# A change to a kernel

A Trainium2 kernel in Tile for eight cores. Each change is traced through the code before it is run; then its result is given, and at the end why.

## The inputs

From the reference program:

~~~python
kernel_name = 'mk_adaln_d1_jaxref_r8_bd6605'
~~~

The reference program's inputs, by name, type and shape, before any split over the cores:

~~~text
L0_attn_x: bfloat16 [1, 1024, 512]
L0_attn_in_proj_w: bfloat16 [18560, 512]
L0_attn_conv_w: bfloat16 [10240, 1, 4]
L0_attn_conv_b: bfloat16 [10240]
L0_attn_dt_bias: bfloat16 [128]
L0_attn_A_log: bfloat16 [128]
L0_attn_D: bfloat16 [128]
L0_attn_norm_w: bfloat16 [8192]
L0_attn_out_proj_w: bfloat16 [512, 8192]
L0_ffn_weight: bfloat16 [512, 512]
L0_ffn_bias: bfloat16 [512]
L0_c: bfloat16 [1, 512]
L0_wmod: bfloat16 [512, 3072]
~~~

## The kernel

This version passes the check below.

~~~python
from concourse import mybir
import concourse.bass as bass
BF = mybir.dt.bfloat16
F32 = mybir.dt.float32
ALU = mybir.AluOpType
AF = mybir.ActivationFunctionType
S = 1024
HID = 512
NCH = 8
CL = 128
HPC = 16
GROUPS = [list(range(8))]
PE_CONV = (6, 7, 8, 9)
G0 = 5
PE_CONV1 = (7,)
def input_shard_spec():
    ax = ("core_a", "core_b", "hbm")
    return {
        "L0_attn_dt_bias": (ax,),
        "L0_attn_A_log": (ax,),
        "L0_attn_D": (ax,),
        "L0_attn_norm_w": (ax,),
        "L0_attn_out_proj_w": (None, ax),
        "L0_wmod": (None, ax),
    }
def kernel(tc, ins, outs):
    nc = tc.nc
    out = outs[0]
    x = ins["L0_attn_x"]
    w_in = ins["L0_attn_in_proj_w"]
    conv_w = ins["L0_attn_conv_w"]
    conv_b = ins["L0_attn_conv_b"]
    w_out = ins["L0_attn_out_proj_w"]
    wmod = ins["L0_wmod"]
    V, A, P, T, SY = nc.vector, nc.scalar, nc.gpsimd, nc.tensor, nc.sync
    ACT_ENG, DVE_ENG = mybir.EngineType.Activation, mybir.EngineType.DVE
    pid = nc.partition_id()
    with (
        tc.sbuf_pool(name="const", bufs=1) as cp,
        tc.sbuf_pool(name="work", bufs=2) as wp,
        tc.psum_pool(name="ps", bufs=2) as pp,
    ):
        def after(inst, first):
            tc.add_manual_dep(inst.ins, first.ins.name, mybir.DependencyInfo(mybir.DependencyClass.Sync, mybir.DependencyReason.DATA), reason="load behind the gather")
        xo = cp.tile([128, HID], BF, name="xo")
        SY.dma_start(out=xo[:], in_=x[0, bass.ds(pid * 128, 128), :])
        cT = cp.tile([128, 4], BF, name="cT")
        A.dma_start(out=cT[:], in_=ins["L0_c"].rearrange("o (k p) -> p (o k)", p=128))
        wm = cp.tile([128, 4, 384], BF, name="wm")
        A.dma_start(out=wm[:], in_=wmod.rearrange("(k p) c -> p k c", p=128))
        wraw = cp.tile([128, 18, HID], BF, name="wraw")
        wdt = cp.tile([16, HID], BF, name="wdt")
        SY.dma_start(out=wraw[:, 0, :], in_=w_in[bass.ds(pid * 128 + 16384, 128), :])
        SY.dma_start(out=wraw[:, 1, :], in_=w_in[bass.ds(pid * 128 + 17408, 128), :])
        SY.dma_start(out=wdt[:], in_=w_in[bass.ds(pid * 16 + 18432, 16), :])
        for i in range(2):
            SY.dma_start(out=wraw[:, 2 + 4 * i:6 + 4 * i, :], in_=w_in[bass.ds(pid * 1024 + (8192 + 512 * i), 512), :].rearrange("(t p) d -> p t d", p=128))
        ident = cp.tile([128, 128], BF, name="ident")
        P.memset(ident[:], 1.0)
        P.affine_select(out=ident[:], in_=ident[:], pattern=[[1, 128]], compare_op=ALU.is_equal, fill=0.0, base=0, channel_multiplier=-1)
        mhalf = cp.tile([128, 8], F32, name="mhalf")
        V.memset(mhalf[:], -0.5)
        epst = cp.tile([128, 1], F32, name="epst")
        V.memset(epst[:], 1e-5)
        ones = cp.tile([128, 128], BF, name="ones")
        V.memset(ones[:], 1.0)
        A.preload_act_table_set("natural_log_exp_and_others")
        cw = cp.tile([128, 10, 4], BF, name="cw")
        cb = cp.tile([128, 10], BF, name="cb")
        dtb = cp.tile([128, HPC], BF, name="dtb")
        alog = cp.tile([128, HPC], BF, name="alog")
        P.dma_start(out=cw[:, 0:1, :], in_=conv_w[bass.ds(pid * 128 + 8192, 128), :, :].rearrange("p a k -> p a k"))
        P.dma_start(out=cw[:, 1:2, :], in_=conv_w[bass.ds(pid * 128 + 9216, 128), :, :].rearrange("p a k -> p a k"))
        P.dma_start(out=cw[:, 2:10, :], in_=conv_w[bass.ds(pid * 1024, 1024), :, :].rearrange("(t p) a k -> p t (a k)", p=128))
        SY.dma_start(out=dtb[:], in_=ins["L0_attn_dt_bias"][:].unsqueeze(0).broadcast_to([128, HPC]))
        SY.dma_start(out=alog[:], in_=ins["L0_attn_A_log"][:].unsqueeze(0).broadcast_to([128, HPC]))
        tri = cp.tile([128, 128], BF, name="tri")
        P.memset(tri[:], 1.0)
        P.affine_select(out=tri[:], in_=tri[:], pattern=[[1, 128]], compare_op=ALU.is_ge, fill=0.0, base=0, channel_multiplier=-1)
        ut = cp.tile([128, 128], BF, name="ut")
        P.memset(ut[:], 1.0)
        P.affine_select(out=ut[:], in_=ut[:], pattern=[[-1, 128]], compare_op=ALU.is_gt, fill=0.0, base=0, channel_multiplier=1)
        halo = cp.tile([128, 10, 4], BF, name="halo")
        P.memset(halo[:], 0.0)
        wT = cp.tile([128, 4, 18, 128], BF, name="wT")
        hT = cp.tile([128, NCH, 4, CL], BF, name="hT")
        modv = cp.tile([128, 8, 3], F32, name="modv")
        mod = modv[:].rearrange("p r c -> p (r c)")
        evac = [0]
        def w_tile(t, tag="tp", dve=False):
            tp = pp.tile([128, 512], BF, name="tp", tag=tag)
            for k in range(4):
                T.transpose(tp[:, k * 128:(k + 1) * 128], wraw[:, t, k * 128:(k + 1) * 128], ident[:])
            evac[0] += 1
            if dve or evac[0] % 2:
                V.tensor_copy(wT[:, :, t, :], tp[:].rearrange("p (k e) -> p k e", k=4))
            else:
                A.copy(wT[:, :, t, :], tp[:].rearrange("p (k e) -> p k e", k=4))
        with tc.manual_schedule(engines={ACT_ENG, DVE_ENG, mybir.EngineType.SP, mybir.EngineType.PE, mybir.EngineType.Pool}):
            st1 = cp.tile([128, 6], F32, name="st1")
            mv1 = cp.tile([128, 2], F32, name="mv1")
            V.bn_stats(st1[:], xo[:])
            V.bn_aggr(mv1[:], st1[:])
            ce = cp.tile([128, 4], F32, name="ce")
            A.activation(ce[:], cT[:], AF.Exp, scale=-1.0)
            lnv = cp.tile([128, 1], F32, name="lnv")
            A.activation(lnv[:], mv1[:, 1:2], AF.Ln, bias=epst[:])
            rs1 = cp.tile([128, 1], F32, name="rs1")
            A.activation(rs1[:], lnv[:], AF.Exp, scale=-0.5)
            csf = cp.tile([128, 4], F32, name="csf")
            V.tensor_scalar(ce[:], ce[:], 1.0, None, ALU.add)
            V.reciprocal(ce[:], ce[:])
            V.tensor_tensor(csf[:], cT[:], ce[:], ALU.mult)
            cs = cp.tile([128, 4, 2], BF, name="cs")
            V.tensor_copy(cs[:, :, 0], csf[:])
            V.tensor_tensor(cs[:, :, 1], csf[:], cs[:, :, 0], ALU.subtract)
            xn1 = cp.tile([128, HID], BF, name="xn1")
            V.tensor_scalar(xn1[:], xo[:], mv1[:, 0:1], rs1[:], ALU.subtract, ALU.mult)
            with tc.collective(replica_groups=GROUPS, shared_outs=[hT[:], modv[:]], sems=2) as cc:
                tp = pp.tile([128, 512], BF, name="tp", tag="tp")
                for k in range(4):
                    T.transpose(tp[:, k * 128:(k + 1) * 128], xn1[:, k * 128:(k + 1) * 128], ident[:])
                hs = cp.tile([128, 4, CL], BF, name="hs")
                hcopy = V.tensor_copy(hs[:].rearrange("p k t -> p (k t)"), tp[:])
                inc = cc.remote_dma_broadcast_einops(hT[:], hs[:], remote_sem=cc.sems[1], repeat="R p k t -> S p R k t")
                cc.wait_inc(cc.sems[1], inc, acquire=[hT[:]])
                mps = pp.tile([128, 3, 2], F32, name="mps", tag="yp")
                for v in range(3):
                    for k in range(4):
                        T.matmul(mps[:, v, :], lhsT=wm[:, k, v * 128:(v + 1) * 128], rhs=cs[:, k, :], start=(k == 0), stop=(k == 3))
                mown = cp.tile([128, 3], F32, name="mown")
                V.tensor_reduce(mown[:], mps[:], axis=mybir.AxisListType.X, op=ALU.add)
                inc = cc.remote_dma_broadcast_einops(modv[:], mown[:], remote_sem=cc.sems[0], repeat="R p v -> S p R v")
                cc.wait_inc(cc.sems[0], inc, acquire=[modv[:]])
            cwf = cp.tile([128, 10, 4], F32, name="cwf")
            P.tensor_copy(cwf[:], cw[:])
            dgw = cp.tile([128, len(PE_CONV), 4, 128], BF, name="dgw")
            for n, t in enumerate(PE_CONV):
                for q in range(4):
                    P.tensor_scalar(dgw[:, n, q, :], ident[:], cwf[:, t, q:q + 1], None, ALU.mult)
            after(SY.dma_start(out=cb[:, 0:1], in_=conv_b[bass.ds(pid * 128 + 8192, 128)].rearrange("(p a) -> p a", a=1)), hcopy)
            SY.dma_start(out=cb[:, 1:2], in_=conv_b[bass.ds(pid * 128 + 9216, 128)].rearrange("(p a) -> p a", a=1))
            SY.dma_start(out=cb[:, 2:10], in_=conv_b[bass.ds(pid * 1024, 1024)].rearrange("(t p) -> p t", p=128))
            dd = cp.tile([128, 8], BF, name="dd")
            dv = ins["L0_attn_D"][:].rearrange("(t two) -> two t", two=2)
            for i in range(2):
                after(SY.dma_start(out=dd[i * 64:(i + 1) * 64, :], in_=dv[i:i + 1, :].broadcast_to([64, 8])), hcopy)
            woraw = cp.tile([128, 4, 1024], BF, name="woraw")
            after(SY.dma_start(out=woraw[:], in_=w_out.rearrange("(t p) i -> p t i", p=128)), hcopy)
            nw = cp.tile([128, 8], BF, name="nw")
            after(SY.dma_start(out=nw[:], in_=ins["L0_attn_norm_w"][:].rearrange("(t p) -> p t", p=128)), hcopy)
            for i in range(2):
                after(SY.dma_start(out=wraw[:, 10 + 4 * i:14 + 4 * i, :], in_=w_in[bass.ds(pid * 1024 + 512 * i, 512), :].rearrange("(t p) d -> p t d", p=128)), hcopy)
            wfraw = cp.tile([128, 4, HID], BF, name="wfraw")
            after(SY.dma_start(out=wfraw[:], in_=ins["L0_ffn_weight"].rearrange("(t p) i -> p t i", p=128)), hcopy)
            fbias = cp.tile([128, 4], BF, name="fbias")
            after(SY.dma_start(out=fbias[:], in_=ins["L0_ffn_bias"][:].rearrange("(t p) -> p t", p=128)), hcopy)
            xown = [cp.tile([16 * G0, HID], BF, name="xown0"), cp.tile([128 - 16 * G0, HID], BF, name="xown1")]
            for z in range(NCH):
                g_, zz = (0, z) if z < G0 else (1, z - G0)
                after(SY.dma_start(out=xown[g_][16 * zz:16 * zz + 16, :], in_=x[0, bass.ds(pid * 16 + 128 * z, 16), :]), hcopy)
            for t in range(2):
                w_tile(t)
            wdT = cp.tile([128, 4, 16], BF, name="wdT")
            tp = pp.tile([128, 512], BF, name="tp", tag="tp")
            for k in range(4):
                T.transpose(tp[:, k * 16:(k + 1) * 16], wdt[:, k * 128:(k + 1) * 128], ident[0:16, 0:16])
            V.tensor_copy(wdT[:].rearrange("p k c -> p (k c)"), tp[:, 0:64])
            eal = cp.tile([128, HPC], F32, name="eal")
            for t in range(2, 10):
                w_tile(t, ("dp", "tp")[t % 2])
                if t == 3:
                    A.activation(eal[:], alog[:], AF.Exp)
            V.tensor_scalar(mod[:, 4:8], mod[:, 4:8], 1.0, None, ALU.add)
            for k in range(4):
                V.tensor_scalar(hT[:, 0:4, k, :], hT[:, 0:4, k, :], mod[:, 4 + k:5 + k], mod[:, k:k + 1], ALU.mult, ALU.add)
            for k in range(4):
                if k < 2:
                    mod_done = V.tensor_scalar(hT[:, 4:8, k, :], hT[:, 4:8, k, :], mod[:, 4 + k:5 + k], mod[:, k:k + 1], ALU.mult, ALU.add)
                else:
                    A.activation(hT[:, 4:8, k, :], hT[:, 4:8, k, :], AF.Identity, scale=mod[:, 4 + k:5 + k], bias=mod[:, k:k + 1])
            dps = pp.tile([128, NCH, HPC], F32, name="dps", tag="yp")
            for z in range(NCH):
                for k in range(4):
                    T.matmul(dps[:, z, :], lhsT=hT[:, z, k, :], rhs=wdT[:, k, :], start=(k == 0), stop=(k == 3))
            zt = cp.tile([128, NCH, HPC], F32, name="zt")
            V.tensor_tensor(zt[:], dps[:], dtb[:].unsqueeze(1).broadcast_to([128, NCH, HPC]), ALU.add)
            za = cp.tile([128, NCH, HPC], F32, name="za")
            A.activation(za[:], zt[:], AF.Abs)
            A.activation(za[:], za[:], AF.Exp, scale=-1.0)
            A.activation(za[:], za[:], AF.Ln, bias=1.0)
            dt = cp.tile([128, NCH, HPC], F32, name="dt")
            V.scalar_tensor_tensor(dt[:], zt[:], 0.0, za[:], ALU.max, ALU.add)
            V.tensor_scalar(dt[:], dt[:], 100.0, 0.0, ALU.min, ALU.max)
            av = cp.tile([128, NCH, HPC], BF, name="av")
            V.scalar_tensor_tensor(av[:], dt[:], -1.0, eal[:].unsqueeze(1).broadcast_to([128, NCH, HPC]), ALU.mult, ALU.mult)
        dec = cp.tile([128, 3, NCH, HPC], F32, name="dec")
        cbf = cp.tile([128, 10], F32, name="cbf")
        xs = cp.tile([128, 10, S], BF, name="xs")
        sg = cp.tile([128, 8, S], BF, name="sg")
        def in_proj_mm(t, hf):
            ps = pp.tile([128, 4, CL], F32, name="ips", tag="ip")
            for k in range(4):
                T.matmul(ps[:], lhsT=wT[:, k, t, :], rhs=hT[:, 4 * hf:4 * hf + 4, k, :], start=(k == 0), stop=(k == 3))
            return ps[:].rearrange("p a b -> p (a b)")
        def gate(j, hf, ps):
            A.activation(sg[:, j, hf * 512:(hf + 1) * 512], ps, AF.Silu)
        def conv_u(t, hf, ps):
            u = wp.tile([128, 516], BF, name="u", bufs=6)
            V.tensor_copy(u[:, 0:4], halo[:, t, :])
            A.copy(u[:, 4:516], ps)
            if hf == 0:
                V.tensor_copy(halo[:, t, :], u[:, 512:516])
            return u
        def conv_dve(t, u):
            pr = wp.tile([128, 4, 512], BF, name="pr", bufs=1)
            for q in range(4):
                V.tensor_scalar(pr[:, q, :], u[:, 1 + q:513 + q], cwf[:, t, q:q + 1], None, ALU.mult)
            V.tensor_tensor(pr[:, 0:2, :], pr[:, 0:2, :], pr[:, 2:4, :], ALU.add)
            co = wp.tile([128, 512], BF, name="co", bufs=6)
            V.tensor_tensor(co[:], pr[:, 0, :], pr[:, 1, :], ALU.add)
            return co
        def conv_pe(t, u, tag):
            ps = pp.tile([128, 512], F32, name="cps", tag=tag)
            for q in range(4):
                T.matmul(ps[:], lhsT=dgw[:, PE_CONV.index(t), q, :], rhs=u[:, 1 + q:513 + q], start=(q == 0), stop=(q == 3))
            return ps
        def conv_silu(t, hf, co):
            A.activation(xs[:, t, hf * 512:(hf + 1) * 512], co[:], AF.Silu, bias=cbf[:, t:t + 1])
        ems, ras, sv = {}, {}, {z: {} for z in range(NCH)}
        def RA(z):
            ra = wp.tile([128, HPC, 128], BF, name="ra", bufs=3)
            P.tensor_tensor(ra[:], av[:, z, :].unsqueeze(2).broadcast_to([128, HPC, 128]), tri[:].unsqueeze(1).broadcast_to([128, HPC, 128]), ALU.mult)
            ras[z] = ra
        def DF(z):
            em = wp.tile([128, HPC, 128], BF, name="em", bufs=4)
            for q in range(4):
                dp = pp.tile([128, 512], F32, name="dp", tag="dp")
                T.matmul(dp[:], lhsT=ut[:], rhs=ras[z][:, q * 4:(q + 1) * 4, :].rearrange("p h l -> p (h l)"), start=True, stop=True)
                A.activation(em[:, q * 4:(q + 1) * 4, :].rearrange("p h l -> p (h l)"), dp[:], AF.Exp)
            ems[z] = em
        def tok(z):
            return slice(z * 128, (z + 1) * 128)
        def TR(z):
            xdt = wp.tile([128, HPC, 64], BF, name="xdt")
            for q in range(2):
                tp = pp.tile([128, 512], BF, name="tp", tag="tp")
                for i in range(4):
                    T.transpose(tp[:, i * 128:(i + 1) * 128], xs[:, 2 + 4 * q + i, tok(z)], ident[:])
                V.tensor_tensor(xdt[:, 8 * q:8 * q + 8, :], tp[:].rearrange("p (h c) -> p h c", h=8), dt[:, z, 8 * q:8 * q + 8].unsqueeze(2).broadcast_to([128, 8, 64]), ALU.mult)
            sv[z]["xdt"] = xdt
            if z < NCH - 1:
                tp = pp.tile([128, 512], BF, name="tp", tag="tp")
                T.transpose(tp[:, 0:128], xs[:, 0, tok(z)], ident[:])
                btok = wp.tile([128, 128], BF, name="btok")
                V.tensor_copy(btok[:], tp[:, 0:128])
                xdec = wp.tile([128, HPC, 64], BF, name="xdec")
                P.tensor_tensor(xdec[:], xdt[:], dec[:, 0, z, :].unsqueeze(2).broadcast_to([128, HPC, 64]), ALU.mult)
                sv[z].update(btok=btok, xdec=xdec)
        def CBM(z):
            em = ems[z]
            cbp = pp.tile([128, 128], F32, name="cbp", tag="tp")
            T.matmul(cbp[:], lhsT=xs[:, 0, tok(z)], rhs=xs[:, 1, tok(z)], start=True, stop=True)
            cbm = wp.tile([128, 128], BF, name="cbm")
            V.tensor_tensor(cbm[:], cbp[:], tri[:], ALU.mult)
            V.tensor_tensor(em[:], em[:], cbm[:].unsqueeze(1).broadcast_to([128, HPC, 128]), ALU.mult)
        def YO(z):
            st_prev = sv[z - 1]["st"]
            tl = wp.tile([128, HPC, 64], BF, name="tl")
            for q in range(2):
                yo = pp.tile([128, 512], F32, name="dp", tag="dp")
                T.matmul(yo[:], lhsT=xs[:, 1, tok(z)], rhs=st_prev[:, q * 512:(q + 1) * 512], start=True, stop=True)
                V.tensor_tensor(tl[:, 8 * q:8 * q + 8, :], yo[:].rearrange("p (h c) -> p h c", h=8), dec[:, 1, z, 8 * q:8 * q + 8].unsqueeze(2).broadcast_to([128, 8, 64]), ALU.mult)
            sv[z]["tl"] = tl
        def STD(z):
            if 0 < z < NCH - 1:
                std = wp.tile([128, HPC, 64], F32, name="std", bufs=1)
                P.tensor_tensor(std[:], sv[z - 1]["st"][:].rearrange("p (h c) -> p h c", h=HPC), dec[:, 2, z, :].unsqueeze(2).broadcast_to([128, HPC, 64]), ALU.mult)
                sv[z]["std"] = std
        def SP(z):
            if z == NCH - 1:
                return
            st = wp.tile([128, 1024], BF, name="st")
            for q in range(2):
                sp = pp.tile([128, 512], F32, name="dp", tag="dp")
                T.matmul(sp[:], lhsT=sv[z]["btok"][:], rhs=sv[z]["xdec"][:, 8 * q:8 * q + 8, :].rearrange("p h c -> p (h c)"), start=True, stop=True)
                if z > 0:
                    V.tensor_tensor(st[:, q * 512:(q + 1) * 512], sv[z]["std"][:, 8 * q:8 * q + 8, :].rearrange("p h c -> p (h c)"), sp[:], ALU.add)
                else:
                    V.tensor_copy(st[:, q * 512:(q + 1) * 512], sp[:])
            sv[z]["st"] = st
        def C(z):
            em, xdt, tl = ems[z], sv[z]["xdt"], sv[z].get("tl")
            g = wp.tile([128, 8, 128], BF, name="g")
            yps = [pp.tile([128, 4, 128], F32, name="yp", tag="yp") for q in range(2)]
            for q in range(2):
                for i in range(4):
                    T.matmul(yps[q][:, i, :], lhsT=diagD[:, 4 * q + i, :], rhs=xs[:, 2 + 4 * q + i, tok(z)], start=(i == 0), stop=False)
            if tl is not None:
                for j in range(8):
                    T.matmul(yps[j // 4][:, j % 4, :], lhsT=tl[:, 2 * j:2 * j + 2, :].rearrange("p h c -> p (h c)"), rhs=ident[:], start=False, stop=False)
            for q in range(2):
                for h in range(8):
                    i, e = h // 2, h % 2
                    T.matmul(yps[q][64 * e:64 * e + 64, i, :], lhsT=xdt[:, 8 * q + h, :], rhs=em[:, 8 * q + h, :], start=False, stop=(h >= 6))
                V.tensor_tensor(g[:, 4 * q:4 * q + 4, :], yps[q][:], sg[:, 4 * q:4 * q + 4, tok(z)], ALU.mult)
            sv[z]["g"] = g
        def SQ(z):
            g2 = wp.tile([128, 8, 128], BF, name="g2", bufs=1)
            n = 2 if z == NCH - 1 else 1
            for q in range(n):
                sl = slice(8 // n * q, 8 // n * (q + 1))
                A.activation(g2[:, sl, :], sv[z]["g"][:, sl, :], AF.Square)
            sv[z]["g2"] = g2
        def OP(z):
            op = pp.tile([128, 512], F32, name="op", tag="ip")
            for j in range(8):
                T.matmul(op[:], lhsT=sv[z]["g"][:, j, :], rhs=woT[:, j, :], start=(j == 0), stop=(j == 7))
            sv[z]["op"] = op
        def SS(z):
            ssq = pp.tile([128, 1], F32, name="ssq", tag="tp")
            for j in range(8):
                T.matmul(ssq[:], lhsT=sv[z]["g2"][:, j, :], rhs=ones[:, 0:1], start=(j == 0), stop=(j == 7))
            vs = wp.tile([128, 1], F32, name="vs")
            rs = wp.tile([128, 1], F32, name="rs")
            if z < 3:
                V.tensor_scalar(vs[:], ssq[:], 1.0 / 1024, 1e-5, ALU.mult, ALU.add)
                P.tensor_tensor(rs[:], vs[:], mhalf[:, 0:1], ALU.pow)
            else:
                A.activation(vs[:], ssq[:], AF.Ln, scale=1.0 / 1024, bias=epst[:])
                A.activation(rs[:], vs[:], AF.Exp, scale=-0.5)
            A.activation(send[:, z, :], sv[z]["op"][:], AF.Copy, scale=rs[:])
        woT = cp.tile([128, 8, HID], BF, name="woT")
        nwf = cp.tile([128, 8], F32, name="nwf")
        ddf = cp.tile([128, 8], F32, name="ddf")
        diagD = cp.tile([128, 8, 128], BF, name="diagD")
        gg = cp.tile([128, 2, 4], F32, name="gg")
        gsg = cp.tile([128, 4], F32, name="gsg")
        with tc.manual_schedule(engines={ACT_ENG, DVE_ENG, mybir.EngineType.PE, mybir.EngineType.Pool}):
            us, cos = {}, {}
            sps = pp.tile([128, 3, 128], F32, name="sps", tag="yp")
            for t in range(10):
                us[t] = conv_u(t, 0, in_proj_mm(t, 0))
                if t == 1:
                    for i, l in enumerate((ut, tri, ones)):
                        T.matmul(sps[:, i, :], lhsT=l[:], rhs=av[:].rearrange("p z h -> p (z h)"), start=True, stop=True)
                    A.activation(dec[:].rearrange("p a z h -> p a (z h)"), sps[:], AF.Exp)
                    RA(0)
                    RA(1)
                    RA(2)
                if t not in PE_CONV:
                    cos[t] = conv_dve(t, us[t])
                if t == 7:
                    DF(0)
            V.tensor_copy(cbf[:], cb[:])
            P.tensor_copy(ddf[:], dd[:])
            for j in range(8):
                P.tensor_scalar(diagD[:, j, :], ident[:], ddf[:, j:j + 1], None, ALU.mult)
            P.tensor_copy(nwf[:], nw[:])
            P.tensor_scalar(mod[:, 16:20], mod[:, 16:20], 1.0, None, ALU.add)
            for i, v in enumerate((2, 5)):
                mv = mod[:, 4 * v:4 * v + 4]
                V.tensor_scalar(gg[:, i, :], mv, -1.0, None, ALU.mult)
                V.tensor_tensor(gg[:, i, :], gg[:, i, :], mv, ALU.max)
                V.tensor_scalar(gg[:, i, :], gg[:, i, :], 0.25, None, ALU.max)
                V.tensor_scalar(gsg[:], mv, 0.0, 2.0, ALU.is_ge, ALU.mult)
                V.tensor_scalar(gsg[:], gsg[:], -1.0, None, ALU.add)
                V.tensor_tensor(gg[:, i, :], gg[:, i, :], gsg[:], ALU.mult)
            DF(1)
            w = 10
            for t in (0, 1, 6, 2, 7, 3, 8, 4, 9, 5):
                if t in PE_CONV:
                    cos[t] = conv_pe(t, us[t], "yp")
                    for i in range(2):
                        w_tile(w, dve=True)
                        w += 1
                conv_silu(t, 0, cos[t])
            pend = []
            def flush(n):
                while len(pend) > n:
                    conv_silu(*pend.pop(0))
            def ev(kind, t, ps):
                if kind == "x":
                    u1 = conv_u(t, 1, ps)
                    pend.append((t, 1, conv_pe(t, u1, "dp") if t in PE_CONV1 else conv_dve(t, u1)))
                else:
                    gate(t, 0 if kind == "h" else 1, ps)
            def mm(kind, t):
                return in_proj_mm(t if kind == "x" else 10 + t, 0 if kind == "h" else 1)
            def do(*items):
                for kind, t in items:
                    ev(kind, t, mm(kind, t))
                    flush(2)
            do(("h", 0), ("h", 1))
            TR(0)
            CBM(0)
            do(("h", 2), ("h", 3))
            for o in range(4):
                A.activation(wfraw[:, o, :], wfraw[:, o, :], AF.Sign)
            for o in range(4):
                V.tensor_scalar(woraw[:, o, :], woraw[:, o, :], gg[:, 0, o:o + 1], None, ALU.mult)
            do(("x", 0), ("h", 4))
            SP(0)
            do(("h", 5))
            for j in range(8):
                tp = pp.tile([128, 512], BF, name="tp", tag="tp")
                for o in range(4):
                    T.transpose(tp[:, o * 128:(o + 1) * 128], woraw[:, o, j * 128:(j + 1) * 128], ident[:])
                V.tensor_scalar(woT[:, j, :], tp[:], nwf[:, j:j + 1], None, ALU.mult)
                if j == 3:
                    do(("h", 6))
            do(("x", 1), ("h", 7))
            RA(3)
            RA(4)
            send = cp.tile([128, NCH, HID], BF, name="send", tag="wraw")
            wfT = cp.tile([128, 4, HID], BF, name="wfT")
            diagb = cp.tile([128, 4, 128], BF, name="diagb")
            sel = cp.tile([128, 176], BF, name="sel")
            for z in range(4):
                C(z)
                STD(z + 1)
                TR(z + 1)
                YO(z + 1)
                SQ(z)
                if z == 0:
                    do(("x", 2), ("g", 0))
                    CBM(1)
                    do(("g", 1))
                    OP(0)
                    SS(0)
                    do(("x", 3), ("g", 2))
                    SP(1)
                    do(("x", 4))
                elif z == 1:
                    flush(0)
                    DF(2)
                    OP(1)
                    DF(3)
                    CBM(2)
                    p0 = mm("x", 5)
                    DF(4)
                    RA(5)
                    SS(1)
                    ev("x", 5, p0)
                    SP(2)
                    do(("x", 6), ("g", 3), ("g", 4))
                elif z == 2:
                    do(("x", 7), ("g", 5))
                    CBM(3)
                    OP(2)
                    do(("x", 8))
                    SS(2)
                    do(("g", 6), ("x", 9))
                    SP(3)
                    do(("g", 7))
                    flush(0)
                    RA(6)
                else:
                    CBM(4)
                    A.preload_act_table_set("natural_log_exp_and_others")
                    DF(5)
                    OP(3)
                    RA(7)
                    for o in range(4):
                        V.tensor_scalar(wfraw[:, o, :], wfraw[:, o, :], gg[:, 1, o:o + 1], None, ALU.mult)
                    SS(3)
                    SP(4)
            recv = cp.tile([128, NCH, HID], BF, name="recv", tag="woraw")
            fin = cp.tile([16 * G0, NCH, HID], BF, name="fin", tag="wT")
            fin1 = cp.tile([128 - 16 * G0, NCH, HID], BF, name="fin1", tag="hT")
            def ffn_weights():
                for i in range(4):
                    tp = pp.tile([128, 512], BF, name="tp", tag="tp")
                    for o in range(4):
                        T.transpose(tp[:, o * 128:(o + 1) * 128], wfraw[:, o, i * 128:(i + 1) * 128], ident[:])
                    A.copy(wfT[:, i, :], tp[:])
            def ffn_bias():
                sbs = cp.tile([128, 4, 2], BF, name="sbs")
                V.tensor_copy(sbs[:, :, 0], mod[:, 12:16])
                V.tensor_tensor(sbs[:, :, 1], mod[:, 12:16], sbs[:, :, 0], ALU.subtract)
                bps = pp.tile([128, 4, 2], F32, name="bps", tag="tp")
                for o in range(4):
                    for i in range(4):
                        T.matmul(bps[:, o, :], lhsT=wfT[:, i, o * 128:(o + 1) * 128], rhs=sbs[:, i, :], start=(i == 0), stop=(i == 3))
                gbb = cp.tile([128, 4], F32, name="gbb")
                bsum = cp.tile([128, 4], F32, name="bsum")
                V.tensor_reduce(bsum[:], bps[:], axis=mybir.AxisListType.X, op=ALU.add)
                V.tensor_tensor(gbb[:], gg[:, 1, :], fbias[:], ALU.mult)
                V.tensor_tensor(gbb[:], gbb[:], bsum[:], ALU.add)
                for o in range(4):
                    V.tensor_scalar(diagb[:, o, :], ident[:], gbb[:, o:o + 1], None, ALU.mult)
                for i in range(4):
                    V.tensor_scalar(wfT[:, i, :], wfT[:, i, :], mod[:, 16 + i:17 + i], None, ALU.mult)
                V.memset(sel[:], 0.0)
                with nc.allow_low_precision("one-hot"):
                    V.tensor_reduce(sel[:, 80:96], ident[:].rearrange("p (r t) -> p t r", t=16), axis=mybir.AxisListType.X, op=ALU.add)
            def exchange(i, z0, G, cc):
                inc = cc.remote_dma_broadcast_einops(recv[:, z0:z0 + G, :], send[:, z0:z0 + G, :], remote_sem=cc.sems[2 * i], rearrange="R (S t) z F -> S (R t) z F", sizes={"t": 16})
                cc.wait_inc(cc.sems[2 * i], inc, acquire=[recv[:, z0:z0 + G, :]])
            def finish(i, z0, G, cc):
                M = 16 * G
                fo = (fin, fin1)[i]
                fp = pp.tile([M, 512], F32, name="fp", tag="yp")
                T.matmul(fp[:], lhsT=ones[:, 0:M], rhs=diagb[:].rearrange("p o c -> p (o c)"), start=True, stop=False)
                acc = pp.tile([M, 512], F32, name="acc", tag="ip")
                T.matmul(acc[:], lhsT=ident[0:M, 0:M], rhs=xown[i][:], start=True, stop=False)
                for zz in range(G):
                    T.matmul(acc[:], lhsT=sel[:, 80 - 16 * zz:80 - 16 * zz + M], rhs=recv[:, z0 + zz, :], start=False, stop=(zz == G - 1))
                st2 = wp.tile([M, 6], F32, name="st2")
                mv2 = wp.tile([M, 2], F32, name="mv2")
                V.bn_stats(st2[:], acc[:])
                V.bn_aggr(mv2[:], st2[:])
                lv2 = wp.tile([M, 1], F32, name="lv2")
                rs2 = wp.tile([M, 1], F32, name="rs2")
                A.activation(lv2[:], mv2[:, 1:2], AF.Ln, bias=epst[0:M, :])
                A.activation(rs2[:], lv2[:], AF.Exp, scale=-0.5)
                x2 = wp.tile([M, HID], F32, name="x2", tag=("x2", "pr")[i], bufs=1)
                xn2 = wp.tile([M, HID], BF, name="xn2", tag=("xn2", "u")[i], bufs=(1, 6)[i])
                V.tensor_scalar(xn2[:], acc[:], mv2[:, 0:1], rs2[:], ALU.subtract, ALU.mult)
                A.copy(x2[:], acc[:])
                h2 = wp.tile([128, 4, M], BF, name="h2", tag=("h2", "u")[i], bufs=(1, 6)[i])
                tp = pp.tile([128, 4, M], BF, name="tp", tag="tp")
                for k in range(4):
                    T.transpose(tp[:, k, :], xn2[:, k * 128:(k + 1) * 128], ident[0:M, 0:M])
                V.tensor_copy(h2[:], tp[:])
                for k in range(4):
                    T.matmul(fp[:], lhsT=h2[:, k, :], rhs=wfT[:, k, :], start=False, stop=(k == 3))
                res = wp.tile([M, HID], BF, name="res", tag=("res", "u")[i], bufs=(1, 6)[i])
                V.tensor_tensor(res[:], fp[:], x2[:], ALU.add)
                inc = cc.remote_dma_broadcast_einops(fo[:], res[:], remote_sem=cc.sems[2 * i + 1], repeat="R p f -> S p R f")
                cc.wait_inc(cc.sems[2 * i + 1], inc, acquire=[fo[:]])
                for zz in range(G):
                    q = (SY, A)[zz % 2] if i == 1 else SY
                    q.dma_start(out=out[0, (z0 + zz) * 128:(z0 + zz + 1) * 128, :].rearrange("(r t) f -> t r f", t=16), in_=fo[16 * zz:16 * zz + 16, :, :])
            with tc.collective(replica_groups=GROUPS, shared_outs=[recv[:], fin[:], fin1[:]], sems=4) as cc:
                for z in range(4, 8):
                    C(z)
                    if z < 7:
                        STD(z + 1)
                        TR(z + 1)
                        YO(z + 1)
                        SQ(z)
                        CBM(z + 1)
                        OP(z)
                        if z < 6:
                            DF(z + 2)
                        SS(z)
                        SP(z + 1)
                    else:
                        SQ(z)
                        OP(z)
                        SS(z)
                    if z == 4:
                        exchange(0, 0, G0, cc)
                        ffn_weights()
                    if z == 5:
                        ffn_bias()
                    if z == 6:
                        finish(0, 0, G0, cc)
                exchange(1, G0, NCH - G0, cc)
                finish(1, G0, NCH - G0, cc)
~~~

## The check

Each version is built for the chip and then run in the instruction-level simulator with its race detector on. The run must end, and the outputs must be finite and agree with the reference within bounds. A version can fail by a data race, a semaphore race, a deadlock, NaN or inf, wrong values, a read of memory that it has not written, or a refusal by the build. The simulator fills memory that was never written with NaN and refuses most reads of bytes that still belong to an earlier tile. Tile gives a tile its slot at its first write; tiles of one tag take their slots in the order in which the code first writes them, while other ready work may be reordered; a deadlock over slots is found when the kernel is built.

## Change 1, to the kernel above

~~~diff
--- before.py
+++ after.py
@@ -249,7 +249,9 @@
                     T.transpose(tp[:, i * 128:(i + 1) * 128], xs[:, 2 + 4 * q + i, tok(z)], ident[:])
                 V.tensor_tensor(xdt[:, 8 * q:8 * q + 8, :], tp[:].rearrange("p (h c) -> p h c", h=8), dt[:, z, 8 * q:8 * q + 8].unsqueeze(2).broadcast_to([128, 8, 64]), ALU.mult)
             sv[z]["xdt"] = xdt
+        def TB(z):
             if z < NCH - 1:
+                xdt = sv[z]["xdt"]
                 tp = pp.tile([128, 512], BF, name="tp", tag="tp")
                 T.transpose(tp[:, 0:128], xs[:, 0, tok(z)], ident[:])
                 btok = wp.tile([128, 128], BF, name="btok")
@@ -289,9 +291,8 @@
                 else:
                     V.tensor_copy(st[:, q * 512:(q + 1) * 512], sp[:])
             sv[z]["st"] = st
-        def C(z):
-            em, xdt, tl = ems[z], sv[z]["xdt"], sv[z].get("tl")
-            g = wp.tile([128, 8, 128], BF, name="g")
+        def CD(z):
+            tl = sv[z].get("tl")
             yps = [pp.tile([128, 4, 128], F32, name="yp", tag="yp") for q in range(2)]
             for q in range(2):
                 for i in range(4):
@@ -299,6 +300,10 @@
             if tl is not None:
                 for j in range(8):
                     T.matmul(yps[j // 4][:, j % 4, :], lhsT=tl[:, 2 * j:2 * j + 2, :].rearrange("p h c -> p (h c)"), rhs=ident[:], start=False, stop=False)
+            sv[z]["yps"] = yps
+        def CY(z):
+            em, xdt, yps = ems[z], sv[z]["xdt"], sv[z]["yps"]
+            g = wp.tile([128, 8, 128], BF, name="g")
             for q in range(2):
                 for h in range(8):
                     i, e = h // 2, h % 2
@@ -313,7 +318,7 @@
                 A.activation(g2[:, sl, :], sv[z]["g"][:, sl, :], AF.Square)
             sv[z]["g2"] = g2
         def OP(z):
-            op = pp.tile([128, 512], F32, name="op", tag="ip")
+            op = pp.tile([128, 512], F32, name="op", tag="yp" if z < 4 else "ip")
             for j in range(8):
                 T.matmul(op[:], lhsT=sv[z]["g"][:, j, :], rhs=woT[:, j, :], start=(j == 0), stop=(j == 7))
             sv[z]["op"] = op
@@ -366,7 +371,10 @@
                 V.tensor_scalar(gsg[:], mv, 0.0, 2.0, ALU.is_ge, ALU.mult)
                 V.tensor_scalar(gsg[:], gsg[:], -1.0, None, ALU.add)
                 V.tensor_tensor(gg[:, i, :], gg[:, i, :], gsg[:], ALU.mult)
+            RA(3)
             DF(1)
+            for o in range(4):
+                V.tensor_scalar(woraw[:, o, :], woraw[:, o, :], gg[:, 0, o:o + 1], None, ALU.mult)
             w = 10
             for t in (0, 1, 6, 2, 7, 3, 8, 4, 9, 5):
                 if t in PE_CONV:
@@ -375,14 +383,19 @@
                         w_tile(w, dve=True)
                         w += 1
                 conv_silu(t, 0, cos[t])
-            pend = []
+            RA(4)
+            pend, ut_ = [], []
             def flush(n):
                 while len(pend) > n:
                     conv_silu(*pend.pop(0))
+            def convs(n=9):
+                while ut_ and n:
+                    t, u1 = ut_.pop(0)
+                    pend.append((t, 1, conv_pe(t, u1, "dp") if t in PE_CONV1 else conv_dve(t, u1)))
+                    n -= 1
             def ev(kind, t, ps):
                 if kind == "x":
-                    u1 = conv_u(t, 1, ps)
-                    pend.append((t, 1, conv_pe(t, u1, "dp") if t in PE_CONV1 else conv_dve(t, u1)))
+                    ut_.append((t, conv_u(t, 1, ps)))
                 else:
                     gate(t, 0 if kind == "h" else 1, ps)
             def mm(kind, t):
@@ -390,81 +403,79 @@
             def do(*items):
                 for kind, t in items:
                     ev(kind, t, mm(kind, t))
-                    flush(2)
-            do(("h", 0), ("h", 1))
+            def wo(js):
+                for j in js:
+                    tp = pp.tile([128, 512], BF, name="tp", tag="tp")
+                    for o in range(4):
+                        T.transpose(tp[:, o * 128:(o + 1) * 128], woraw[:, o, j * 128:(j + 1) * 128], ident[:])
+                    V.tensor_scalar(woT[:, j, :], tp[:], nwf[:, j:j + 1], None, ALU.mult)
+            do(("h", 0))
             TR(0)
+            do(("h", 1))
+            TB(0)
             CBM(0)
             do(("h", 2), ("h", 3))
             for o in range(4):
                 A.activation(wfraw[:, o, :], wfraw[:, o, :], AF.Sign)
-            for o in range(4):
-                V.tensor_scalar(woraw[:, o, :], woraw[:, o, :], gg[:, 0, o:o + 1], None, ALU.mult)
-            do(("x", 0), ("h", 4))
+            wo(range(4))
+            do(("h", 4), ("x", 0))
             SP(0)
             do(("h", 5))
-            for j in range(8):
-                tp = pp.tile([128, 512], BF, name="tp", tag="tp")
-                for o in range(4):
-                    T.transpose(tp[:, o * 128:(o + 1) * 128], woraw[:, o, j * 128:(j + 1) * 128], ident[:])
-                V.tensor_scalar(woT[:, j, :], tp[:], nwf[:, j:j + 1], None, ALU.mult)
-                if j == 3:
-                    do(("h", 6))
-            do(("x", 1), ("h", 7))
-            RA(3)
-            RA(4)
+            wo(range(4, 8))
+            do(("h", 6), ("x", 1))
+            convs()
+            do(("h", 7))
+            CD(0)
             send = cp.tile([128, NCH, HID], BF, name="send", tag="wraw")
             wfT = cp.tile([128, 4, HID], BF, name="wfT")
             diagb = cp.tile([128, 4, 128], BF, name="diagb")
             sel = cp.tile([128, 176], BF, name="sel")
             for z in range(4):
-                C(z)
+                CY(z)
+                items = [
+                    [("x", 2), ("g", 0), ("x", 3), ("g", 1), ("x", 4), ("g", 2)],
+                    [("x", 5), ("g", 3), ("x", 6), ("g", 4)],
+                    [("x", 7), ("x", 8), ("g", 5), ("x", 9), ("g", 6), ("g", 7)],
+                    [],
+                ][z]
+                do(*items[0:2])
+                YO(z + 1)
                 STD(z + 1)
                 TR(z + 1)
-                YO(z + 1)
+                flush(0)
+                convs(1)
                 SQ(z)
-                if z == 0:
-                    do(("x", 2), ("g", 0))
-                    CBM(1)
-                    do(("g", 1))
-                    OP(0)
-                    SS(0)
-                    do(("x", 3), ("g", 2))
-                    SP(1)
-                    do(("x", 4))
-                elif z == 1:
-                    flush(0)
+                if z == 1:
                     DF(2)
-                    OP(1)
+                do(*items[2:3])
+                TB(z + 1)
+                CBM(z + 1)
+                flush(0)
+                convs(1)
+                OP(z)
+                do(*items[3:4])
+                if z == 1:
                     DF(3)
-                    CBM(2)
-                    p0 = mm("x", 5)
-                    DF(4)
-                    RA(5)
-                    SS(1)
-                    ev("x", 5, p0)
-                    SP(2)
-                    do(("x", 6), ("g", 3), ("g", 4))
-                elif z == 2:
-                    do(("x", 7), ("g", 5))
-                    CBM(3)
-                    OP(2)
-                    do(("x", 8))
-                    SS(2)
-                    do(("g", 6), ("x", 9))
-                    SP(3)
-                    do(("g", 7))
-                    flush(0)
-                    RA(6)
-                else:
-                    CBM(4)
+                if z == 3:
                     A.preload_act_table_set("natural_log_exp_and_others")
                     DF(5)
-                    OP(3)
                     RA(7)
                     for o in range(4):
                         V.tensor_scalar(wfraw[:, o, :], wfraw[:, o, :], gg[:, 1, o:o + 1], None, ALU.mult)
-                    SS(3)
-                    SP(4)
+                SP(z + 1)
+                flush(0)
+                convs()
+                do(*items[4:5])
+                SS(z)
+                if z == 1:
+                    DF(4)
+                    RA(5)
+                do(*items[5:])
+                convs()
+                if z == 2:
+                    flush(0)
+                    RA(6)
+                CD(z + 1)
             recv = cp.tile([128, NCH, HID], BF, name="recv", tag="woraw")
             fin = cp.tile([16 * G0, NCH, HID], BF, name="fin", tag="wT")
             fin1 = cp.tile([128 - 16 * G0, NCH, HID], BF, name="fin1", tag="hT")
@@ -534,14 +545,16 @@
                     q.dma_start(out=out[0, (z0 + zz) * 128:(z0 + zz + 1) * 128, :].rearrange("(r t) f -> t r f", t=16), in_=fo[16 * zz:16 * zz + 16, :, :])
             with tc.collective(replica_groups=GROUPS, shared_outs=[recv[:], fin[:], fin1[:]], sems=4) as cc:
                 for z in range(4, 8):
-                    C(z)
+                    CY(z)
                     if z < 7:
+                        YO(z + 1)
                         STD(z + 1)
                         TR(z + 1)
-                        YO(z + 1)
                         SQ(z)
+                        OP(z)
+                        TB(z + 1)
                         CBM(z + 1)
-                        OP(z)
+                        CD(z + 1)
                         if z < 6:
                             DF(z + 2)
                         SS(z)
~~~

### Trace

1. Hunks in order.
 - `TR` is split. `TB(z)` takes the B transpose (tag `tp`), `btok` and `xdec`, and reads `sv[z]["xdt"]`.
 - `C` is split. `CD(z)` opens both `yp` PSUM tiles, with the diagD and `tl` matmuls, and stores `sv[z]["yps"]`. `CY(z)` adds the `xdt`/`em` matmuls and evacuates to `g`.
 - `OP` uses tag `yp` for z < 4, `ip` afterwards.
 - `RA(3)`, `RA(4)` and the `woraw` scaling move earlier.
 - `ev("x")` queues into `ut_`; `convs` does the convolution later; `do` no longer flushes.
 - `wo(js)` replaces the woT loop.
 - The z = 0..3 loop is reordered, with `CD(0)` before it and `CD(z + 1)` at each trip's end.
 - The collective loop runs `CY(z)`, and `CD(z + 1)` before `DF`, `SS` and `SP`.

2. `TR`/`TB`. `TR(0)` sets `sv[0]["xdt"]` before `TB(0)` reads it, and in each trip `TR(z + 1)` precedes `TB(z + 1)`. `SP(0)` follows `TB(0)`, and `SP(z + 1)` follows `TB(z + 1)`, so `btok` and `xdec` exist. For z = 7, `TB` does nothing and `SP(7)` returns first. The names resolve.

3. `ra`, bufs=3. `RA(0..2)` fill three slots. `RA(3)` needs ra 0 free: its reader `DF(0)` is issued at `t == 7`, earlier. `RA(4)` needs ra 1, read by `DF(1)`, which precedes it. `RA(5)` needs ra 2, read by `DF(2)` in the z = 1 trip before it; `RA(6)` needs ra 3, read by `DF(3)`; `RA(7)` needs ra 4, read by `DF(4)`. Every release comes from an earlier line.

4. `em`, bufs=4. `DF(4)` (trip 1) reuses em 0, last read in `CY(0)`. `DF(5)` (trip 3) reuses em 1, read in `CY(1)`. `DF(6)` at z = 4 reuses em 2. No wait on later work.

5. Early `woraw` scaling: does `gg` exist? The loop writing `gg[:, i, :]` stands directly above, and the DMA writing `woraw` is earlier and a tracked dependency. `wo(range(4))` transposes after the scaling, and `nwf` was copied before. `recv`, sharing tag `woraw`, is first written after all `wo` calls.

6. Deferred convolutions. x0 and x1 are drained by `convs()` before `do(("h", 7))`. In trip 0, x2 goes at the first `convs(1)`, x3 at the second, x4 at the final `convs()`; few `u` slots (of six) are live at once. In trip 2, x7 goes through `conv_pe(..., "dp")` at the first `convs(1)` and is read by the next `flush(0)`, ahead of `SP(3)`, which also wants `dp`. x8 and x9 are converted by the second `convs(1)` and the last `convs()`, then the `z == 2` flush empties `pend`. Could `YO(4)` or `TR(4)` in trip 3 read unwritten `xs[:, :, 512:640]`? All ten half-1 silus are issued by that flush, so no.

7. `yp`, first loop. The pool has `bufs=2`; its tags are `tp`, `dp`, `ip` and `yp`, eight 2 KiB banks, so all of PSUM. `CD(0)` takes both `yp` slots; the earlier `sps` and conv tiles are read beforehand by the `dec` Exp and by `conv_silu`. `CY(0)` evacuates both with `V.tensor_tensor(g[...], yps[q][:], ...)`. `OP(0)` then takes one, read by the last line of `SS(0)`. `CD(1)` at the trip's end takes two, one after that read. The same holds for trips 1, 2 and 3, ending with `CD(4)`. No blockage here.

8. State across `CD`..`CY`: between them no other `yp` tile may be opened, since both slots are live until `CY`'s two evacuations. For z = 4: `CY(4)` frees both, `OP(4)` uses `ip`, `CD(5)` takes both, then `DF(6)`, `SS(4)`, `SP(5)` use `dp` and `tp`; `exchange(0, ...)` uses no PSUM; `ffn_weights` uses `tp`. Closed for that trip. For z = 5: `CY(5)` frees, `CD(6)` takes both, and `ffn_bias` opens `bps` with `tag="tp"`. Also closed.

9. z = 6: `CY(6)` frees both, `YO(7)`, `TR(7)`, `OP(6)` (tag `ip`), `CBM(7)`, then `CD(7)` writes both `yp` tiles with `start=(i == 0)` matmuls. Then `SS(6)`, and `if z == 6: finish(0, 0, G0, cc)`. That opens `fp = pp.tile([M, 512], F32, name="fp", tag="yp")` and writes it at once with `T.matmul(fp[:], lhsT=ones[:, 0:M], ...)`. Can it get a slot? Slot one holds `yps(7)[0]`, slot two `yps(7)[1]`. Each is released only after all its accessors, whose last are the matmuls and `V.tensor_tensor` of `CY(7)`, traced in the next trip.

10. Could `CY(7)` overtake? The whole collective block is inside `tc.manual_schedule(engines={ACT_ENG, DVE_ENG, mybir.EngineType.PE, ...})`, so the PE takes the code's order: the `fp` matmul comes ahead of the `CY(7)` matmuls. The Trainium skill's TensorE page likewise has MATMULs start and complete in program order. So `fp` waits for `yps(7)`'s release, which waits for `CY(7)`, which stands behind `fp` on the PE. Before the change, `C(6)` had opened and closed its `yp` tiles before `finish(0)`, and `C(7)` opened its own afterwards. No hunk alters the tag of `fp`. The cycle is closed.

11. Remaining places. `acc` (`ip`) in `finish(0)` follows `OP(6)` and its read in `SS(6)`; no conflict. `finish(1)` comes after `CY(7)`, with `yp` free. Nothing adds SBUF tags.

12. Weighing: data flow, `ra`, `em`, `u` and `dp` all close. The one fault is the third `yp` tile wanted while `CD(7)` holds both slots, certain on every schedule and met while slots are assigned. The forecast is a deadlock found at build time.

Verdict before the run: it deadlocks (chance of passing: 3 in 100).

### Result

The version deadlocked.

~~~text
concourse.bass_interp.DeadlockException: Deadlock detected!
Tile fp_1882 (needed by I-1883, InstMatmult from kernel.py::515) is waiting for a slot of tag 'yp' of pool 'ps' (bufs=2); all of that tag's slots are held by yp_1850, yp_1851.
If the tiles on a line above must be live at the same time, raise bufs= for their tag or give some of them another tag.
Core 0, ins I-1885, InstMatmult from kernel.py::517 deadlocked waiting for instruction I-1883, InstMatmult from kernel.py::515 to start in instruction I-1885
Core 0, ins I-1886, InstMatmult from kernel.py::519 deadlocked waiting for instruction I-1885, InstMatmult from kernel.py::517 to start in instruction I-1886
Core 0, ins I-1887, InstMatmult from kernel.py::519 deadlocked waiting for instruction I-1886, InstMatmult from kernel.py::519 to start in instruction I-1887
Core 0, ins I-1888, InstMatmult from kernel.py::519 deadlocked waiting for instruction I-1887, InstMatmult from kernel.py::519 to start in instruction I-1888
Core 0, ins I-1893, InstBNStats from kernel.py::522 deadlocked waiting for instruction I-1890, InstMatmult from kernel.py::519 to complete in instruction I-1893
Core 0, ins I-1894, InstBNStatsAggregate from kernel.py::523 deadlocked waiting for instruction I-1893, InstBNStats from kernel.py::522 to complete in instruction I-1894
Core 0, ins I-1897, InstActivation from kernel.py::526 deadlocked waiting for instruction I-1894, InstBNStatsAggregate from kernel.py::523 to complete in instruction I-1897
Core 0, ins I-1898, InstActivation from kernel.py::527 deadlocked waiting for instruction I-1897, 
~~~

## Trying a fix

Step 9 of the trace found this fault and step 10 its cycle. fp_1882, needed by I-1883 at line 515, is the `fp` tile of `finish(0, 0, G0, cc)`; the holders yp_1850 and yp_1851 are the two `yps` tiles of `CD(7)`. The rest of the cut message follows from that wait.

~~~diff
--- before.py
+++ after.py
@@ -512,5 +512,5 @@
                 M = 16 * G
                 fo = (fin, fin1)[i]
-                fp = pp.tile([M, 512], F32, name="fp", tag="yp")
+                fp = pp.tile([M, 512], F32, name="fp", tag=("dp", "yp")[i])
                 T.matmul(fp[:], lhsT=ones[:, 0:M], rhs=diagb[:].rearrange("p o c -> p (o c)"), start=True, stop=False)
                 acc = pp.tile([M, 512], F32, name="acc", tag="ip")
~~~

In `finish(0)`, `fp` now takes a `dp` slot. The last `dp` users, `DF(7)` and `YO(7)`, are read on earlier lines, and `SP(7)` returns at once. `CD(7)` keeps both `yp` slots until `CY(7)`, and `finish(1)` opens `fp` in `yp` after that. PSUM stays at eight banks, as `fp` fills at most one. The remaining risk is a fault in the reordered loops that the deadlock hid; the slot counts show none. Chance of passing: 91 in 100.

The patched version passed the check.

The run confirms that tag `dp` is free for `fp` in `finish(0)`, and that the reordered loops hide no second fault the check sees; the patched version was not run on a chip. `DF(7)` is not among the last users of `dp`: `SP(6)` follows it, and `YO(7)` then takes the last two `dp` tiles before `finish(0)`. All of these tiles are read on earlier lines, so the conclusion stands. The patch cures the fault and keeps the early `CD(7)`. It gives up one `dp` slot during `finish(0)`, where no other tile wants it. Issuing `CD(7)` after `finish(0)` is another place to mend, at the price of that early start.

## Why change 1 failed

A tile's slot is released only after all of that tile's accessors, and under the manual schedule a PE instruction that waits for a slot must not stand ahead of the PE instructions that lead to its release. Before the change, `C(6)` opened and evacuated its pair within one call, and `C(7)` opened its own after `finish(0)`, so no `yp` tile was live across that call.

On a chip. The build stops while the instructions are being ordered, so no program exists and nothing reaches a chip.

The trace in hindsight. Steps 9 and 10 decided it, and they hold.

Step 6 has one slip: "x8 and x9 are converted by the second `convs(1)` and the last `convs()`". In trip 2, `items[3:4]` is x9, so the `convs()` directly after `SP(z + 1)` and `flush(0)` converts it; the last `convs()` of that trip finds `ut_` empty. The conclusion that the flush empties `pend` stands.

The doubts on `ra`, `em`, `u`, `dp` and the half-1 convolutions are settled for the simulator by the patched version, which differs from the failing one in the tag of `fp` for `finish(0)`.

To carry over. When a change makes PSUM tiles live across a loop boundary, list every other tile of the same tag written between their first write and last read, including helpers called in only one trip, and see that those live at one time, together with the tiles carried across, fit in `bufs`.
